# Causal attention with relative position bias followed by a token-shift channel mix

A Trainium2 kernel in raw Bass, and a series of changes to it. Each change is traced through the code, then its result is given.

The kernel walks 32 steps, one per batch and pair of heads, and each step runs 16 slots, one per row of scores. PE makes scores, transposes, the value mix and the projections; DVE adds the bias and finds each row's extreme; ACT does the exponentials; both DVE and ACT empty the two `ps_t` buffers as `EVACUATOR` assigns them. From step 9 on, a finished 128-token tile of an earlier batch also goes through the output projection, two normalizations and the gated channel mix, sharing the PSUM tensor `ps_m` with the next pair's projection chunks. The last batch is finished after the loop in two wide halves. Everything is ordered by hand-counted semaphores; `s_chain` counts 13 per tile.

## The inputs

The reference program's inputs, by name, type and shape:

~~~text
L0_attn_x: float32 [4, 1024, 128]
L0_attn_qkv: float32 [128, 3, 16, 64]
L0_attn_out_w: float32 [16, 64, 128]
L0_attn_rpe_bias: float32 [16, 256]
L0_ffn_W_r: float32 [128, 128]
L0_ffn_W_k: float32 [128, 128]
L0_ffn_W_v: float32 [128, 128]
L0_ffn_mu_r: float32 [128]
L0_ffn_mu_k: float32 [128]
~~~

## The kernel

This version passes the check below. Parts that the changes do not touch are left out, as marked.

~~~python
import concourse.bass as bass
from concourse import mybir
from contextlib import ExitStack
F32 = mybir.dt.float32
F32R = mybir.dt.float32r
ALU = mybir.AluOpType
ACT = mybir.ActivationFunctionType
BATCH, SEQ, C = 4, 1024, 128
HEADS, D, SPAN = 16, 64, 256
P = 128
PAIRS = HEADS // 2
PAIR_STEPS = BATCH * PAIRS
TILES = SEQ // P
GROUP = 4
NEAR = SPAN + P
FAR = SEQ - NEAR
BANK = 512
SHORTEST = 256
MASKED = 30000.0
EPS = 1e-5
SCALE = -(D ** -0.5)
ROWS = [(h, i) for g in range(TILES // GROUP) for h in range(2) for i in range(GROUP * g, GROUP * g + GROUP)]
NROWS = len(ROWS)
LEAD = 4
PSLOTS = 8
def bank_list():
    out = []
    for r, (_, i) in enumerate(ROWS):
        for b0 in range(0, i + 1, 4):
            out.append((r, b0, min(4, i + 1 - b0)))
    return out
def score_at(r):
    if r < NROWS // 2:
        return BANK * (r % 4)
    width = P * (ROWS[r][1] + 1)
    return SEQ * (r % 2) + ((SEQ - width) // 2 if width - BANK < SHORTEST else 0)
def score_end(r):
    return score_at(r) + P * (ROWS[r][1] + 1 if ROWS[r][1] >= GROUP else GROUP)
def rows_since(r):
    return next(k for k in range(1, NROWS)
                if score_at((r - k) % NROWS) < score_end(r) and score_at(r) < score_end((r - k) % NROWS))
BANKS = bank_list()
NBANKS = len(BANKS)
EVACUATOR = "010110010100010101110111"
def evacuated(engine, k):
    return sum(int(c) == engine for c in EVACUATOR[:k + 1])
EVACUATED = [evacuated(engine, NBANKS) for engine in range(2)]
PROJ_SLOTS = (2, 3, 5, 7, 10, 14)
NPROJ = len(PROJ_SLOTS)
OUT_PROJ, LN1_RSTD, LN1 = 0, 1, 2
X1_T, SHIFT = 4, 4
X1_BANK = 4
LATE_SLOT = 8
RK_PROJ, GATE = 9, 11
V_PROJ, LN2_RSTD, LN2 = 12, 15, 15
TILE_MATMULS = (OUT_PROJ, RK_PROJ, V_PROJ)
WIDE = 4
MIX_FAR = (2, 5)
MIX_NEAR = 11
TILE_LAG = PAIRS + 1
CH = 13
INV_READY = (4, 13)
INV_BANK = (5, 21)
def build(nc, x, qkv, out_w, rpe, w_r, w_k, w_v, mu_r, mu_k, out):
    seq_d = nc.dram_tensor("bias_by_distance", (HEADS, 4 * P), F32, kind="Internal").ap()
    toeplitz = bass.AP(seq_d.tensor, 0, [[4 * P, HEADS], [1, P], [1, NEAR]])
    mix_d = nc.dram_tensor("mix_transposed", (PAIR_STEPS, P, SEQ), F32, kind="Internal").ap()
    inv_d = nc.dram_tensor("inverse_sums", (2, 2, 2 * GROUP, P), F32, kind="Internal").ap()
    xt_d = nc.dram_tensor("x_transposed", (BATCH, P, SEQ), F32, kind="Internal").ap()
    x_tiles = x.rearrange("b (t p) c -> p (b t) c", p=P)
# ... lines 71 to 74 left out
    with ExitStack() as ctx:
        def sb(name, shape, dt=F32):
            return ctx.enter_context(nc.sbuf_tensor(name, shape, dt))
        def ps(name, shape):
            return ctx.enter_context(nc.psum_tensor(name, shape, F32))
        def sem(name):
            return ctx.enter_context(nc.semaphore(name))
# ... lines 82 to 182 left out
        def drive(step):
            for n in range(PAIR_STEPS):
                step(n, prev=n > 0, tile_too=n >= TILE_LAG, more=n + 1 < PAIR_STEPS)
        def proj_bank(m, c):
            if m == 0:
                return (ps_m[:, :], ps_o[:, :], ps_s[1][:, 0:512], ps_s[1][:, 512:])[c % 4]
            return ps_m[:, :]
        def chunk_of(m, c):
            return (c % 2, c // 2) if m == 0 else (c // 2, c % 2)
        def q_st(h, n):
            return stacks[n % 2][:, 3 * h, :]
        def k_st(h, n, low_part):
            return stacks[n % 2][:, 3 * h + 1 + low_part, :]
        def columns(w):
            return slice(WIDE * P * w, WIDE * P * (w + 1))
        def rows_ahead(n, more, slot):
            if slot + LEAD < NROWS:
                return [(n, slot + LEAD)]
            return [(n + 1, slot + LEAD - NROWS)] if more else []
        block = ctx.enter_context(nc.Block())
        @block.sync
        def _(sp):
            sp.dma_start(rpe_in, rpe).then_inc(s_in_rpe, 16)
            sp.dma_start(x_in[:, 0:TILES, :], x_tiles[:, 0:TILES, :]).then_inc(s_in_x[0], 16)
            sp.dma_start(w_cur[0][:, :, :], qkv_pairs[0, :, :, :]).then_inc(s_w[0], 16)
            sp.dma_start(x_in[:, TILES:, :], x_tiles[:, TILES:, :]).then_inc(s_in_x[1], 16)
            def stack_q(n, h, done, cols=slice(0, SEQ)):
                own, dst = slice(D * h, D * h + D), q_st(h, n)
                sp.dma_start(dst[0:D, cols].bitcast(F32), q_hi[own, cols].bitcast(F32)).then_inc(done, 16)
                sp.dma_start(dst[D:P, cols].bitcast(F32), q_lo[own, cols].bitcast(F32)).then_inc(done, 16)
            def stack_k(n, h, done, cols=slice(0, SEQ)):
                own = slice(D * h, D * h + D)
                for dst, part in ((k_st(h, n, 0), k_hi), (k_st(h, n, 1), k_lo)):
                    for rows in (slice(0, D), slice(D, P)):
                        sp.dma_start(dst[rows, cols].bitcast(F32), part[own, cols].bitcast(F32)).then_inc(done, 16)
            def load_table(n):
                for h in range(2):
                    sp.dma_start(table[n % 2][:, h, 0:NEAR], toeplitz[n % PAIRS * 2 + h, :, :])\
                        .then_inc(s_table[n % 2][h], 16)
# ... lines 222 to 234 left out
            stack_k(0, 0, s_stack[0], second)
            sp.wait_ge(s_xt, BATCH - 1)
            for b in range(1, BATCH):
                sp.dma_start(xt_d[b, :, :], x_t[b - 1]).then_inc(s_xt_dram, 16)
            def load_weights(m):
                sp.wait_ge(s_proj, NPROJ * (m - 1))
                sp.dma_start(w_cur[m % 2][:, :, :], qkv_pairs[m % PAIRS, :, :, :]).then_inc(s_w[m % 2], 16)
            def load_x_transposed(b):
                sp.wait_ge(s_proj, NPROJ * PAIRS * b)
                if b == 1:
                    sp.wait_ge(s_xt_dram, 16 * (BATCH - 1))
                sp.dma_start(x_cur[:, :], xt_d[b, :, :]).then_inc(s_x, 16)
            def store_mix(n, g):
                sp.wait_ge(s_o, 2 * n + g + 2)
                sp.dma_start(mix_d[n, :, GROUP * P * g:GROUP * P * (g + 1)], mix_sb[g][:, :]).then_inc(s_mix_d[g], 16)
            def store_inverse(n, g):
                sp.wait_ge(s_inv_t[g], n + 1)
                sp.dma_start(inv_d[n % 2, g, :, :], inv_t[g][:, :]).then_inc(s_inv_d[g], 16)
            def spread_inverse(n, g):
                sp.wait_ge(s_inv_d[g], 16 * n + 16)
                if n > 0:
                    sp.wait_ge(s_o, 2 * n + g)
                for h in range(2):
                    sums = inv_d[n % 2, g, GROUP * h:GROUP * h + GROUP, :].rearrange("(a i) q -> a (i q)", a=1)
                    sp.dma_start(inv_all[g][D * h:D * h + D, :], sums.broadcast_to([D, GROUP * P]))\
                        .then_inc(s_inv_all[g], 16)
            def tile_loads(e):
                sp.wait_ge(s_chain, CH * e + 1)
                sp.dma_start(x_res[:, :], x_rows[e * P:e * P + P, :]).then_inc(s_xres, 16)
                for g in range(2):
                    sp.wait_ge(s_mix_d[g], 16 * PAIRS * (e // TILES + 1) + 16)
                tiles = mix_d.rearrange("(b r) d (t s) -> b t d r s", r=PAIRS, s=P)
                sp.dma_start(mix_tile[:, :, :], tiles[e // TILES, e % TILES, :, :, :]).then_inc(s_mixt, 16)
            def tile_store(e):
                sp.wait_ge(s_chain, CH * e + 2 * CH)
                sp.dma_start(out_rows[e * P:e * P + P, :], o_tile[:, :]).then_inc(s_store, 16)
            def load_mix_last(first, end):
                for g in range(2):
                    sp.wait_ge(s_mix_d[g], 16 * (PAIR_STEPS - PAIRS + end) + 16)
                for k in range(first, end):
                    sp.dma_start(mix_last[k], mix_d[PAIR_STEPS - PAIRS + k, :, :]).then_inc(last["mix_loaded"], 16)
            def step(n, prev, tile_too, more):
                if more and n > 0:
                    sp.wait_ge(s_biased, NROWS * n + 2)
# ... lines 279 to 290 left out
                else:
                    sp.wait_ge(s_x, 16 * BATCH)
                    sp.wait_ge(s_proj, NPROJ * PAIR_STEPS)
                    sp.dma_start(x_last, x_tiles[:, TILES * (BATCH - 1):, :]).then_inc(last["x_loaded"], 16)
                    sp.wait_ge(s_biased, NROWS * n + 2)
                    load_mix_last(0, PAIRS - 2)
# ... lines 297 to 315 left out
            spread_inverse(PAIR_STEPS - 1, 1)
            tile_store(PAIR_STEPS - TILE_LAG)
            for w in range(TILES // WIDE):
                sp.wait_ge(last["out"], w + 1)
                sp.dma_start(out.rearrange("b (t p) c -> b p t c", p=P)[BATCH - 1, :, WIDE * w:WIDE * (w + 1), :],
                             o_l[:, WIDE * P * w:WIDE * P * (w + 1)].rearrange("p (t c) -> p t c", c=C))\
                    .then_inc(last["stored"], 16)
            sp.wait_ge(last["stored"], 16 * TILES // WIDE)
            sp.wait_ge(s_store, 16 * (BATCH - 1) * TILES + 16)
        @block.gpsimd
        def _(pool):
            pool.memset(ident[:, :], 0.0).then_inc(s_const, 1)
            pool.wait_ge(s_const, 1)
            pool.affine_select(out=ident[:, :], in_=ident[:, :], compare_op=ALU.not_equal, fill=1.0, base=0,
                               pattern=[[-1, P]], channel_multiplier=1).then_inc(s_const, 1)
            pool.memset(above, 1.0).then_inc(s_const, 1)
            pool.wait_ge(s_const, 3)
            pool.affine_select(out=above, in_=above, compare_op=ALU.is_gt, fill=0.0, base=0,
                               pattern=[[P, 2], [-1, SPAN]], channel_multiplier=1).then_inc(s_const, 1)
            for a in range(2):
                pool.memset(table[a][:, :, NEAR:], 0.0).then_inc(s_zero, 1)
            pool.memset(x1_t[:, 0:1], 0.0).then_inc(s_zero, 1)
            pool.memset(eps[:, :], EPS).then_inc(s_zero, 1)
            pool.memset(one[:, :], 1.0).then_inc(s_zero, 1)
            for w in range(TILES // WIDE):
                cols = columns(w)
                pool.wait_ge(last["relu_k"], w + 1)
                nc.gpsimd.tensor_tensor(k_l[:, cols], k_l[:, cols], k_l[:, cols], ALU.mult)\
                    .then_inc(last["k_squared"], 1)
        @block.scalar
        def _(act):
            nc.scalar.preload_act_table_set("natural_log_exp_and_others")
            for a, w in enumerate((w_r, w_k, w_v)):
                act.dma_start(w_raw[:, a, :], w).then_inc(s_in_w, 16)
            act.dma_start(w_cur[1][:, :, :], qkv_pairs[1, :, :, :]).then_inc(s_w[1], 16)
            for a, m in enumerate((mu_r, mu_k)):
                act.dma_start(mu[:, a:a + 1], m.rearrange("(c a) -> c a", a=1)).then_inc(s_in_mu, 16)
            act.dma_start(wo[:, :, :], wo_pairs).then_inc(s_in_w, 16)
            def copy_x(b):
                act.wait_ge(s_setup_t, b + 2)
                nc.scalar.activation(x_t[b - 1], ps_s[0], ACT.Copy).then_inc(s_xt, 1)
            def project(m, c):
                if c == 0 and m > 0:
                    if m == 1:
                        act.wait_ge(s_first, 96)
                    for h in range(2):
                        act.wait_ge(s_stack[h], 96 * m)
                act.wait_ge(s_proj, NPROJ * m + c + 1)
                if c < 4:
                    which, at = chunk_of(m, c)
                    dst, scale = ((q_hi, SCALE), (k_hi, 1.0))[which]
                    half = slice(512 * at, 512 * at + 512)
                    nc.scalar.activation(dst[:, half], proj_bank(m, c), ACT.Copy, scale=scale).then_inc(s_hi, 1)
                else:
                    half = slice(4 * (c - 4), 4 * (c - 4) + 4)
                    if c == 4 and m >= 2:
                        act.wait_ge(s_pv, 2 * m)
                    nc.scalar.activation(v_pair[m % 2][:, half, :],
                                         proj_bank(m, c).rearrange("p (t d) -> p t d", d=P), ACT.Copy).then_inc(s_v, 1)
            def exps(n, r):
                width = P * (ROWS[r][1] + 1)
                act.wait_ge(s_biased, NROWS * n + r + 3)
                if n > 0 and r % (2 * GROUP) == 0:
                    act.wait_ge(s_inv, 2 * n - 1 + r // (2 * GROUP))
                row = prob[:, r % PSLOTS, 0:width]
                nc.scalar.activation(row, row, ACT.Exp, bias=low[:, r:r + 1], scale=-1.0,
                                     accum_out=total[:, r:r + 1]).then_inc(s_exp, 1)
            def evacuate(n, k, tile_too):
                r, b0, nb = BANKS[k]
                h, i = ROWS[r]
                g = i // GROUP
                act.wait_ge(s_pv, 2 * n + g + 1)
                if n == 0 and r == 3 * GROUP:
                    act.wait_ge(s_xt_dram, 16 * (BATCH - 1))
                act.wait_ge(s_tr, NBANKS * (n + 1) + k + 1)
                if k == X1_BANK and tile_too:
                    at = 1 + (n - TILE_LAG) % TILES * P
                    nc.scalar.activation(x1_t[:, at:at + P], ps_t[k % 2][:, P:2 * P], ACT.Copy).then_inc(s_x1t, 1)
                if k == INV_BANK[1]:
                    if n > 0:
                        act.wait_ge(s_inv_d[1], 16 * n)
                    nc.scalar.activation(inv_t[1][:, :], ps_t[k % 2][0:2 * GROUP, 3 * P:], ACT.Copy).then_inc(s_inv_t[1], 1)
                nc.scalar.activation(pt[h][g][:, b0:b0 + nb, P * (i % GROUP):P * (i % GROUP) + P],
                                     ps_t[k % 2][:, 0:nb * P].rearrange("p (b s) -> p b s", s=P),
                                     ACT.Copy).then_inc(s_ev[1], 1)
            def tile_step(n, slot):
                e = n - TILE_LAG
                for which, at in ((0, LN1_RSTD), (1, LN2_RSTD)):
                    if slot == at:
                        act.wait_ge(s_chain, CH * (e + 1) + (3 if which == 0 else 12))
                        nc.scalar.activation(lnv[:, which:which + 1], mv[:, which, 1:2], ACT.Ln,
                                             bias=eps[:, 0:1]).then_inc(s_ln, 1)
                        act.wait_ge(s_ln, 2 * e + which + 1)
                        nc.scalar.activation(rstd[:, which:which + 1], lnv[:, which:which + 1], ACT.Exp,
                                             scale=-0.5).then_inc(s_rstd, 1)
                if slot == RK_PROJ:
                    act.wait_ge(s_e6, e + 1)
                    nc.scalar.activation(gate, ps_m[:, 0:P], ACT.Exp, scale=-1.0)
                    nc.scalar.activation(k_act[:, :], ps_m[:, P:2 * P], ACT.Relu).then_inc(s_sig, 1)
            act.wait_ge(s_setup_t, 2)
            nc.scalar.activation(x_cur[:, SEQ // 2:], ps_s[0][:, SEQ // 2:], ACT.Copy).then_inc(s_x, 16)
            project(0, 0)
            project(0, 1)
            copy_x(1)
            project(0, 2)
            project(0, 3)
            copy_x(2)
            copy_x(3)
            project(0, 4)
            project(0, 5)
            act.wait_ge(s_zero, 5)
            for r in range(LEAD):
                exps(0, r)
            def step(n, prev, tile_too, more):
                for slot in range(NROWS):
                    if more and slot in PROJ_SLOTS:
                        project(n + 1, PROJ_SLOTS.index(slot))
                    if tile_too:
                        tile_step(n, slot)
                    for k in range(NBANKS):
                        if BANKS[k][0] == slot and EVACUATOR[k] == "1":
                            evacuate(n, k, tile_too)
                    for row in rows_ahead(n, more, slot):
                        exps(*row)
            drive(step)
            def ln_rstd(which, w):
                tiles = slice(WIDE * w, WIDE * (w + 1))
                act.wait_ge(last[f"mv{which + 1}"], w + 1)
                nc.scalar.activation(lnv_l[:, which, tiles], mv_l[:, which, tiles, 1], ACT.Ln, bias=eps[:, 0:1])\
                    .then_inc(last[f"ln{which + 1}"], 1)
                act.wait_ge(last[f"ln{which + 1}"], w + 1)
                nc.scalar.activation(rstd_l[:, which, tiles], lnv_l[:, which, tiles], ACT.Exp, scale=-0.5)\
                    .then_inc(last[f"rstd{which + 1}"], 1)
            def copy_x1(w):
                cols = columns(w)
                act.wait_ge(s_chain, CH * ((BATCH - 1) * TILES) + 6)
                act.wait_ge(last["x1_transposed"], w + 1)
                nc.scalar.activation(x1_t[:, 1 + cols.start:1 + cols.stop], ps_s[1][:, cols], ACT.Copy)\
                    .then_inc(last["x1_t"], 1)
            def relu_and_gate(w):
                cols = columns(w)
                act.wait_ge(last["rk_projected"], w + 1)
                nc.scalar.activation(k_l[:, cols], ps_t[w][:, :], ACT.Relu).then_inc(last["relu_k"], 1)
                nc.scalar.activation(gate_l[:, cols], ps_s[0][:, cols], ACT.Abs).then_inc(last["gate"], 1)
                act.wait_ge(last["gate"], 4 * w + 1)
                nc.scalar.activation(gate_l[:, cols], gate_l[:, cols], ACT.Exp, scale=-1.0).then_inc(last["gate"], 1)
                act.wait_ge(last["gate"], 4 * w + 2)
                nc.scalar.activation(gate_l[:, cols], gate_l[:, cols], ACT.Ln, bias=one[:, 0:1])\
                    .then_inc(last["gate"], 1)
                act.wait_ge(last["log_gate"], w + 1)
                nc.scalar.activation(gate_l[:, cols], gate_l[:, cols], ACT.Exp).then_inc(last["gate"], 1)
            tile_step(PAIR_STEPS, LN1_RSTD)
            ln_rstd(0, 0)
            act.wait_ge(s_e4, 1)
            at = 1 + (TILES - 1) * P
            nc.scalar.activation(x1_t[:, at:at + P], ps_m[:, 0:P], ACT.Copy).then_inc(s_x1t, 1)
            copy_x1(0)
            ln_rstd(0, 1)
# ... lines 474 to 481 left out
        def _(dve):
# ... lines 483 to 498 left out
            def project(m, c):
                dve.wait_ge(s_hi, 4 * m + c + 1)
                which, at = chunk_of(m, c)
                hi, lo, scale = ((q_hi, q_lo, SCALE), (k_hi, k_lo, 1.0))[which]
                half = slice(512 * at, 512 * at + 512)
                nc.vector.scalar_tensor_tensor(out=lo[:, half], in0=proj_bank(m, c), scalar=scale,
                                               in1=hi[:, half].bitcast(F32), op0=ALU.mult, op1=ALU.subtract)\
                    .then_inc(s_lo, 1)
            def bias(n, r):
                h, i = ROWS[r]
                width = P * (i + 1)
                if i % GROUP == 0:
                    dve.wait_ge(s_table[n % 2][h], 16 * (n // 2) + 16)
                before = (r - PSLOTS) % NROWS
                dve.wait_ge(s_tr, NBANKS * (n if before > r else n + 1) + sum(b[0] <= before for b in BANKS))
                dve.wait_ge(s_score, NROWS * n + r + 1)
                nc.vector.tensor_tensor_reduce(prob[:, r % PSLOTS, 0:width],
                                               ps_rows[:, score_at(r):score_at(r) + width],
                                               table[n % 2][:, h, 0:width][:, ::-1], 1.0, 3.0e38, ALU.add, ALU.min,
                                               low[:, r:r + 1]).then_inc(s_biased, 1)
            def invert(n, g):
                rows = slice(2 * GROUP * g, 2 * GROUP * (g + 1))
                dve.wait_ge(s_exp, NROWS * n + 2 * GROUP * (g + 1))
                if n > 0:
                    dve.wait_ge(s_tr, NBANKS * n + INV_BANK[g] + 1)
                nc.vector.reciprocal(inv[:, rows], total[:, rows]).then_inc(s_inv, 1)
            def evacuate(n, k):
                r, b0, nb = BANKS[k]
                h, i = ROWS[r]
                g = i // GROUP
                dve.wait_ge(s_pv, 2 * n + g + 1)
                if n == 0 and r == 3 * GROUP:
                    dve.wait_ge(s_xt_dram, 16 * (BATCH - 1))
                dve.wait_ge(s_tr, NBANKS * (n + 1) + k + 1)
                if k == INV_BANK[0]:
                    if n > 0:
                        dve.wait_ge(s_inv_d[0], 16 * n)
                    nc.vector.tensor_copy(inv_t[0][:, :], ps_t[k % 2][0:2 * GROUP, 3 * P:]).then_inc(s_inv_t[0], 1)
                nc.vector.tensor_copy(pt[h][g][:, b0:b0 + nb, P * (i % GROUP):P * (i % GROUP) + P],
                                      ps_t[k % 2][:, 0:nb * P].rearrange("p (b s) -> p b s", s=P)).then_inc(s_ev[0], 1)
            def store_mix(n, g):
                dve.wait_ge(s_pv, 2 * n + g + 3)
                dve.wait_ge(s_mix_d[g], 16 * n + 16)
                dve.wait_ge(s_inv_all[g], 32 * n + 32)
                nc.vector.tensor_tensor(mix_sb[g][:, :], ps_o[:, :], inv_all[g][:, :], ALU.mult).then_inc(s_o, 1)
            def tile_step(n, slot):
                e = n - TILE_LAG
                def link(ins, k):
                    ins.then_inc(s_chain, 1)
                    dve.wait_ge(s_chain, CH * (e + 1) + k)
                if slot == OUT_PROJ:
                    dve.wait_ge(s_e1, e + 1)
                    dve.wait_ge(s_xres, 16 * e + 16)
                    link(nc.vector.tensor_tensor(y1[:, :], ps_m[:, 0:C], x_res[:, :], ALU.add), 1)
                    link(nc.vector.bn_stats(stats[:, 0, :], y1[:, :]), 2)
                    nc.vector.bn_aggr(mv[:, 0, :], stats[:, 0, :]).then_inc(s_chain, 1)
                if slot == LN1:
                    dve.wait_ge(s_rstd, 2 * e + 1)
                    nc.vector.tensor_scalar(x1[:, :], y1[:, :], mv[:, 0, 0:1], rstd[:, 0:1],
                                            ALU.subtract, ALU.mult).then_inc(s_chain, 1)
                if slot == SHIFT:
                    dve.wait_ge(s_x1t, e + 1)
                    at = e % TILES * P
                    for a in range(2):
                        ins = nc.vector.tensor_scalar(shift[:, a, :], x1_t[:, at:at + P], mu[:, 2 + a:3 + a], None,
                                                      ALU.mult)
                    link(ins, 5)
                    for a, dst in enumerate((xr_t, xk_t)):
                        ins = nc.vector.scalar_tensor_tensor(out=dst[:, :], in0=x1_t[:, 1 + at:1 + at + P], scalar=mu[:, a:a + 1],
                                                             in1=shift[:, a, :], op0=ALU.mult, op1=ALU.add)
                    ins.then_inc(s_chain, 1)
                if slot == RK_PROJ:
                    dve.wait_ge(s_sig, e + 1)
                    nc.vector.tensor_tensor(k_act[:, :], k_act[:, :], k_act[:, :], ALU.mult)
                    nc.vector.tensor_scalar(gate1[:, :], gate, 1.0, None, ALU.add).then_inc(s_chain, 1)
                if slot == GATE:
                    dve.wait_ge(s_chain, CH * (e + 1) + 7)
                    nc.vector.reciprocal(gate, gate1[:, :]).then_inc(s_chain, 1)
                if slot == V_PROJ:
                    dve.wait_ge(s_e8, e + 1)
                    dve.wait_ge(s_chain, CH * (e + 1) + 8)
                    link(nc.vector.tensor_tensor(y2[:, :], ps_m[:, 0:C], gate, ALU.mult), 9)
                    link(nc.vector.tensor_tensor(y3, y2[:, :], x1[:, :], ALU.add), 10)
                    link(nc.vector.bn_stats(stats[:, 1, :], y3), 11)
                    nc.vector.bn_aggr(mv[:, 1, :], stats[:, 1, :]).then_inc(s_chain, 1)
                if slot == LN2:
                    dve.wait_ge(s_rstd, 2 * e + 2)
                    dve.wait_ge(s_store, 16 * e + 16)
                    nc.vector.tensor_scalar(o_tile[:, :], y3, mv[:, 1, 0:1], rstd[:, 1:2],
                                            ALU.subtract, ALU.mult).then_inc(s_chain, 1)
            for c in range(4):
                project(0, c)
            for r in range(LEAD):
                bias(0, r)
            dve.wait_ge(s_wt, 1)
            nc.vector.tensor_copy(w_t[:, :, :], ps_t[0][:, 0:3 * P].rearrange("p (a n) -> p a n", a=3)).then_inc(s_wt, 1)
            dve.wait_ge(s_in_mu, 32)
            nc.vector.tensor_scalar(mu[:, 2:4], mu[:, 0:2], -1.0, 1.0, ALU.mult, ALU.add).then_inc(s_mu, 1)
            def empty_banks(n, slot):
                for k in range(NBANKS):
                    if BANKS[k][0] == slot and EVACUATOR[k] == "0":
                        evacuate(n, k)
            def step(n, prev, tile_too, more):
                for slot in range(NROWS):
                    if slot == LATE_SLOT:
                        empty_banks(n, slot)
                    for row in rows_ahead(n, more, slot):
                        bias(*row)
                    if slot in INV_READY:
                        invert(n, INV_READY.index(slot))
                    if more and slot in PROJ_SLOTS[:4]:
                        project(n + 1, PROJ_SLOTS.index(slot))
                    if slot != LATE_SLOT:
                        empty_banks(n, slot)
                    if prev and slot == MIX_FAR[1] + 1:
                        store_mix(n - 1, 1)
                    if slot == MIX_NEAR + 1:
                        store_mix(n, 0)
                    if tile_too:
                        tile_step(n, slot)
            drive(step)
            def add_residual(w):
                cols = columns(w)
                dve.wait_ge(s_tr, NBANKS * (PAIR_STEPS + 1))
                dve.wait_ge(last["x_loaded"], 16)
                dve.wait_ge(last["out_projected"], w + 1)
                nc.vector.tensor_tensor(y1_l[:, cols], ps_s[0][:, cols], x_cur[:, cols], ALU.add)\
                    .then_inc(last["part1"], 1)
            def each(w):
                return range(WIDE * w, WIDE * (w + 1))
            def norm_stats(which, w, y):
                for t in each(w):
                    ins = nc.vector.bn_stats(stats_l[:, which, t, :], y[:, P * t:P * t + P])
                ins.then_inc(last[f"stats{which + 1}"], 1)
                dve.wait_ge(last[f"stats{which + 1}"], w + 1)
                for t in each(w):
                    ins = nc.vector.bn_aggr(mv_l[:, which, t, :], stats_l[:, which, t, :])
                ins.then_inc(last[f"mv{which + 1}"], 1)
            def normed(which, w, y, dst, done):
                dve.wait_ge(last[f"rstd{which + 1}"], w + 1)
                for t in each(w):
                    ins = nc.vector.tensor_scalar(dst[:, P * t:P * t + P], y[:, P * t:P * t + P],
                                                  mv_l[:, which, t, 0:1], rstd_l[:, which, t:t + 1],
                                                  ALU.subtract, ALU.mult)
                ins.then_inc(done, 1)
# ... lines 644 to 663 left out
            def log_gate(w):
                cols = columns(w)
                dve.wait_ge(last["gate"], 4 * w + 3)
                nc.vector.scalar_tensor_tensor(out=gate_l[:, cols], in0=ps_s[0][:, cols], scalar=0.0,
                                               in1=gate_l[:, cols], op0=ALU.min, op1=ALU.subtract)\
                    .then_inc(last["log_gate"], 1)
            def gated_sum(w):
                cols = columns(w)
                dve.wait_ge(last["v_projected"], w + 1)
                dve.wait_ge(last["gate"], 4 * w + 4)
                nc.vector.tensor_tensor(y1_l[:, cols], ps_s[1][:, cols], gate_l[:, cols], ALU.mult)\
                    .then_inc(last["y2"], 1)
                dve.wait_ge(last["y2"], w + 1)
                nc.vector.tensor_tensor(y3_l[:, cols], y1_l[:, cols], x1_l[:, cols], ALU.add)\
                    .then_inc(last["y3"], 1)
                dve.wait_ge(last["y3"], w + 1)
                norm_stats(1, w, y3_l)
            for slot in sorted({OUT_PROJ, LN1}):
                tile_step(PAIR_STEPS, slot)
            add_residual(0)
            add_last_pair(0)
            normed(0, 0, y1_l, x1_l, last["x1"])
            store_mix(PAIR_STEPS - 1, 1)
            tile_step(PAIR_STEPS, SHIFT)
            shift_tokens(0)
            add_residual(1)
            add_last_pair(1)
            normed(0, 1, y1_l, x1_l, last["x1"])
            for slot in sorted({RK_PROJ, GATE}):
                tile_step(PAIR_STEPS, slot)
            shift_tokens(1)
            log_gate(0)
            tile_step(PAIR_STEPS, V_PROJ)
            gated_sum(0)
            tile_step(PAIR_STEPS, LN2)
            log_gate(1)
            normed(1, 0, y3_l, o_l, last["out"])
            gated_sum(1)
            normed(1, 1, y3_l, o_l, last["out"])
        @block.tensor
        def _(pe):
            pe.wait_ge(s_const, 2)
            pe.wait_ge(s_in_rpe, 16)
            for a in range(2):
                ins = nc.tensor.transpose(ps_t[0][:, HEADS * a:HEADS * a + HEADS],
                                          pt[0][0][0:HEADS, 0, P * a:P * a + P], ident[0:HEADS, 0:HEADS])
            ins.then_inc(s_rpe_t, 1)
            def transpose_x(b, first=0, end=TILES):
                pe.wait_ge(s_in_x[min(b, 1)], 16)
                if b == 1:
# ... lines 714 to 717 left out
                for t in range(first, end):
                    ins = nc.tensor.transpose(ps_s[0][:, P * t:P * t + P], x_in[:, TILES * b + t, :], ident[:, :])
                ins.then_inc(s_setup_t, 1)
            transpose_x(0, 0, GROUP)
# ... lines 722 to 728 left out
            def wait_chunk(m, c):
                if 0 <= c < 4:
                    pe.wait_ge(s_lo, 4 * m + c + 1)
                else:
                    pe.wait_ge(s_v, 2 * m + (c - 3 if c > 0 else 0))
            def wait_tile(e, matmuls):
                if matmuls in (0, 1):
                    pe.wait_ge(s_chain, CH * (e + matmuls) + (9 if matmuls == 0 else 1))
                elif matmuls == 2:
                    pe.wait_ge(s_sig, e + 1)
                else:
                    pe.wait_ge(s_chain, CH * (e + 1) + 9)
            def project(m, c, tile_too):
                if c == 0:
                    pe.wait_ge(s_w[m % 2], 16 * (m // 2) + 16)
                    if m == 0:
                        pe.wait_ge(s_x_first, 1)
                    else:
                        pe.wait_ge(s_x, 16 * (m // PAIRS) + 16)
                if m == 0 and c == 2:
                    pe.wait_ge(s_x, 16)
                if m > 0:
                    wait_chunk(m, c - 1)
                elif c >= 4:
                    wait_chunk(m, c - 4)
                if tile_too:
                    wait_tile(m - 1 - TILE_LAG, sum(at < PROJ_SLOTS[c] for at in TILE_MATMULS))
                if c < 4:
                    which, at = chunk_of(m, c)
                    ins = nc.tensor.matmul(proj_bank(m, c), w_cur[m % 2][:, which, :], x_cur[:, 512 * at:512 * at + 512],
                                           start=True, stop=True)
                else:
                    for t in range(4):
                        at = P * (4 * (c - 4) + t)
                        ins = nc.tensor.matmul(proj_bank(m, c)[:, P * t:P * t + P], x_cur[:, at:at + P], w_cur[m % 2][:, 2, :],
                                               start=True, stop=True)
                ins.then_inc(s_proj, 1)
            def score(n, r):
# ... lines 767 to 782 left out
                ins.then_inc(s_score, 1)
            def transpose(n, r, tile_too):
                pe.wait_ge(s_exp, NROWS * n + r + 1)
                for k in (k for k in range(NBANKS) if BANKS[k][0] == r):
# ... lines 787 to 793 left out
                    if k in INV_BANK:
                        g = INV_BANK.index(k)
                        pe.wait_ge(s_inv, 2 * n + g + 1)
                        ins = nc.tensor.transpose(ps_t[k % 2][0:2 * GROUP, 3 * P:],
                                                  inv[:, 2 * GROUP * g:2 * GROUP * (g + 1)], ident[:, :])
                    if k == X1_BANK and tile_too:
                        pe.wait_ge(s_chain, CH * (n - TILE_LAG + 1) + 4)
                        ins = nc.tensor.transpose(ps_t[k % 2][:, P:2 * P], x1[:, :], ident[:, :])
                    ins.then_inc(s_tr, 1)
            def mix(n, g, first, end):
                if first == 0:
                    pe.wait_ge(s_v, 2 * n + 2)
                    for which in range(2):
                        last_bank = max(k for k in range(NBANKS) if ROWS[BANKS[k][0]][1] < GROUP * (g + 1))
                        pe.wait_ge(s_ev[which], EVACUATED[which] * (n + 1) + evacuated(which, last_bank))
                    pe.wait_ge(s_o, 2 * n + g + 1)
                final = GROUP * (g + 1) - 1
                for j in range(first, end):
                    c0 = P * max(0, j - GROUP * g)
                    for h in range(2):
                        ins = nc.tensor.matmul(ps_o[D * h:D * h + D, c0:], v_pair[n % 2][:, j, D * h:D * h + D],
                                               pt[h][g][:, j, c0:], start=(j == 0), stop=(j == final))
                    if j == final:
                        ins.then_inc(s_pv, 1)
            def tile_step(n, slot, more=False):
                e = n - TILE_LAG
                if more and slot in TILE_MATMULS:
                    wait_chunk(n + 1, sum(at <= slot for at in PROJ_SLOTS) - 1)
                if slot in TILE_MATMULS:
                    wait_tile(e, TILE_MATMULS.index(slot))
                if slot == OUT_PROJ:
                    pe.wait_ge(s_mixt, 16 * e + 16)
                    for p in range(PAIRS):
                        ins = nc.tensor.matmul(ps_m[:, 0:C], mix_tile[:, p, :], wo[:, p, :],
                                               start=(p == 0), stop=(p == PAIRS - 1))
                    ins.then_inc(s_e1, 1)
                if slot == RK_PROJ:
                    pe.wait_ge(s_chain, CH * (e + 1) + 6)
                    nc.tensor.matmul(ps_m[:, 0:P], xr_t[:, :], w_t[:, 0, :], start=True, stop=True)
                    nc.tensor.matmul(ps_m[:, P:2 * P], w_t[:, 1, :], xk_t[:, :], start=True, stop=True)\
                        .then_inc(s_e6, 1)
                if slot == V_PROJ:
                    pe.wait_ge(s_chain, CH * (e + 1) + 7)
                    nc.tensor.matmul(ps_m[:, 0:C], k_act[:, :], w_t[:, 2, :], start=True, stop=True).then_inc(s_e8, 1)
            pe.sem_inc(s_tr, NBANKS)
            pe.sem_inc(s_pv, 2)
# ... lines 840 to 845 left out
            transpose_x(3)
            pe.wait_ge(s_xt, BATCH - 1)
            pe.wait_ge(s_lo, 4)
            for r in range(LEAD):
# ... lines 850 to 856 left out
            pe.wait_ge(s_wt, 2)
            def step(n, prev, tile_too, more):
                for slot in range(NROWS):
                    for row in rows_ahead(n, more, slot):
# ... lines 861 to 872 left out
            def out_project(w):
                for t in range(WIDE * w, WIDE * (w + 1)):
                    for p in range(PAIRS - 1):
                        ins = nc.tensor.matmul(ps_s[0][:, P * t:P * t + P], mix_last[p][:, P * t:P * t + P],
                                               wo[:, p, :], start=(p == 0), stop=(p == PAIRS - 2))
                ins.then_inc(last["out_projected"], 1)
            def project_last_pair(w):
                pe.wait_ge(s_o, 2 * (PAIR_STEPS - 1) + w + 2)
                for t in range(WIDE):
                    ins = nc.tensor.matmul(ps_s[1][:, P * (WIDE * w + t):P * (WIDE * w + t) + P],
                                           mix_sb[w][:, P * t:P * t + P], wo[:, PAIRS - 1, :], start=True, stop=True)
                ins.then_inc(last["pair_projected"], 1)
            def transpose_x1(w):
                pe.wait_ge(last["x1"], w + 1)
                for t in range(WIDE * w, WIDE * (w + 1)):
                    ins = nc.tensor.transpose(ps_s[1][:, P * t:P * t + P], x1_l[:, P * t:P * t + P], ident[:, :])
                ins.then_inc(last["x1_transposed"], 1)
            def project_rk(w):
                if w == 0:
                    for which in range(2):
                        pe.wait_ge(s_ev[which], EVACUATED[which] * (PAIR_STEPS + 1))
                pe.wait_ge(last["xrk"], w + 1)
                for t in range(WIDE * w, WIDE * (w + 1)):
# ... lines 896 to 899 left out
            def project_v(w):
                pe.wait_ge(last["k_squared"], w + 1)
                for t in range(WIDE * w, WIDE * (w + 1)):
                    ins = nc.tensor.matmul(ps_s[1][:, P * t:P * t + P], k_l[:, P * t:P * t + P], w_t[:, 2, :],
                                           start=True, stop=True)
                ins.then_inc(last["v_projected"], 1)
            tile_step(PAIR_STEPS, OUT_PROJ)
            pe.wait_ge(last["mix_loaded"], 16 * (PAIRS - 1))
            pe.wait_ge(s_biased, NROWS * PAIR_STEPS + 2)
            out_project(0)
            project_last_pair(0)
            mix(PAIR_STEPS - 1, 1, 0, TILES)
            wait_tile((BATCH - 1) * TILES - 1, 1)
            pe.wait_ge(s_chain, CH * (BATCH - 1) * TILES + 4)
            nc.tensor.transpose(ps_m[:, 0:P], x1[:, :], ident[:, :]).then_inc(s_e4, 1)
            transpose_x1(0)
            out_project(1)
            project_last_pair(1)
            pe.wait_ge(s_x1t, (BATCH - 1) * TILES)
            tile_step(PAIR_STEPS, RK_PROJ)
            project_rk(0)
# ... lines 921 to 925 left out
_INS = ['L0_attn_x', 'L0_attn_qkv', 'L0_attn_out_w', 'L0_attn_rpe_bias', 'L0_ffn_W_r', 'L0_ffn_W_k', 'L0_ffn_W_v',
        'L0_ffn_mu_r', 'L0_ffn_mu_k']
def kernel(**inputs):
# ... lines 929 to 934 left out
    for name in _INS:
        a = _np.ascontiguousarray(inputs[name])
        arrays[f"in_{name}"] = a
        args.append(nc.dram_tensor(f"in_{name}", a.shape, _mybir.dt.from_np(a.dtype), kind="ExternalInput").ap())
    shape = inputs['L0_attn_x'].shape
    args.append(nc.dram_tensor("out_y", shape, _mybir.dt.float32, kind="ExternalOutput").ap())
# ... lines 941 to 944 left out
~~~

## The check

Each version is built for the chip and then run in the instruction-level simulator with its race detector on. The run must end, and the outputs must be finite and agree with the reference within bounds. A version can fail by a data race (a PSUM bank conflict among them), a semaphore race, a deadlock, NaN or inf, wrong values, a read of memory that it has not written, or a refusal by the build. The simulator fills memory that was never written with NaN and refuses most reads of bytes that still belong to an earlier tile.

## Change 1, to the kernel above

~~~diff
--- before.py
+++ after.py
@@ -45,14 +45,14 @@
 def evacuated(engine, k):
     return sum(int(c) == engine for c in EVACUATOR[:k + 1])
 EVACUATED = [evacuated(engine, NBANKS) for engine in range(2)]
-PROJ_SLOTS = (2, 3, 5, 7, 10, 14)
+PROJ_SLOTS = (2, 3, 5, 7, 10, 15)
 NPROJ = len(PROJ_SLOTS)
 OUT_PROJ, LN1_RSTD, LN1 = 0, 1, 2
 X1_T, SHIFT = 4, 4
 X1_BANK = 4
 LATE_SLOT = 8
 RK_PROJ, GATE = 9, 11
-V_PROJ, LN2_RSTD, LN2 = 12, 15, 15
+V_PROJ, LN2_STATS, LN2_RSTD = 12, 13, 15
 TILE_MATMULS = (OUT_PROJ, RK_PROJ, V_PROJ)
 WIDE = 4
 MIX_FAR = (2, 5)
@@ -337,11 +337,24 @@
             pool.memset(x1_t[:, 0:1], 0.0).then_inc(s_zero, 1)
             pool.memset(eps[:, :], EPS).then_inc(s_zero, 1)
             pool.memset(one[:, :], 1.0).then_inc(s_zero, 1)
-            for w in range(TILES // WIDE):
+            def finish_tile(e):
+                pool.wait_ge(s_chain, CH * (e + 1) + 9)
+                nc.gpsimd.tensor_tensor(y3, y2[:, :], x1[:, :], ALU.add).then_inc(s_chain, 1)
+                pool.wait_ge(s_chain, CH * (e + 1) + 12)
+                pool.wait_ge(s_rstd, 2 * e + 2)
+                pool.wait_ge(s_store, 16 * e + 16)
+                nc.gpsimd.tensor_scalar(o_tile[:, :], y3, mv[:, 1, 0:1], rstd[:, 1:2],
+                                        ALU.subtract, ALU.mult).then_inc(s_chain, 1)
+            def square(w):
                 cols = columns(w)
                 pool.wait_ge(last["relu_k"], w + 1)
                 nc.gpsimd.tensor_tensor(k_l[:, cols], k_l[:, cols], k_l[:, cols], ALU.mult)\
                     .then_inc(last["k_squared"], 1)
+            for e in range((BATCH - 1) * TILES - 1):
+                finish_tile(e)
+            square(0)
+            finish_tile((BATCH - 1) * TILES - 1)
+            square(1)
         @block.scalar
         def _(act):
             nc.scalar.preload_act_table_set("natural_log_exp_and_others")
@@ -430,11 +443,13 @@
                 for slot in range(NROWS):
                     if more and slot in PROJ_SLOTS:
                         project(n + 1, PROJ_SLOTS.index(slot))
-                    if tile_too:
+                    if tile_too and slot != RK_PROJ:
                         tile_step(n, slot)
                     for k in range(NBANKS):
                         if BANKS[k][0] == slot and EVACUATOR[k] == "1":
                             evacuate(n, k, tile_too)
+                    if tile_too and slot + 1 == RK_PROJ:
+                        tile_step(n, RK_PROJ)
                     for row in rows_ahead(n, more, slot):
                         exps(*row)
             drive(step)
@@ -549,6 +564,7 @@
                 if slot == OUT_PROJ:
                     dve.wait_ge(s_e1, e + 1)
                     dve.wait_ge(s_xres, 16 * e + 16)
+                    dve.wait_ge(s_chain, CH * (e + 1))
                     link(nc.vector.tensor_tensor(y1[:, :], ps_m[:, 0:C], x_res[:, :], ALU.add), 1)
                     link(nc.vector.bn_stats(stats[:, 0, :], y1[:, :]), 2)
                     nc.vector.bn_aggr(mv[:, 0, :], stats[:, 0, :]).then_inc(s_chain, 1)
@@ -577,15 +593,11 @@
                 if slot == V_PROJ:
                     dve.wait_ge(s_e8, e + 1)
                     dve.wait_ge(s_chain, CH * (e + 1) + 8)
-                    link(nc.vector.tensor_tensor(y2[:, :], ps_m[:, 0:C], gate, ALU.mult), 9)
-                    link(nc.vector.tensor_tensor(y3, y2[:, :], x1[:, :], ALU.add), 10)
+                    nc.vector.tensor_tensor(y2[:, :], ps_m[:, 0:C], gate, ALU.mult).then_inc(s_chain, 1)
+                if slot == LN2_STATS:
+                    dve.wait_ge(s_chain, CH * (e + 1) + 10)
                     link(nc.vector.bn_stats(stats[:, 1, :], y3), 11)
                     nc.vector.bn_aggr(mv[:, 1, :], stats[:, 1, :]).then_inc(s_chain, 1)
-                if slot == LN2:
-                    dve.wait_ge(s_rstd, 2 * e + 2)
-                    dve.wait_ge(s_store, 16 * e + 16)
-                    nc.vector.tensor_scalar(o_tile[:, :], y3, mv[:, 1, 0:1], rstd[:, 1:2],
-                                            ALU.subtract, ALU.mult).then_inc(s_chain, 1)
             for c in range(4):
                 project(0, c)
             for r in range(LEAD):
@@ -604,6 +616,8 @@
                         empty_banks(n, slot)
                     for row in rows_ahead(n, more, slot):
                         bias(*row)
+                    if tile_too and slot == GATE:
+                        tile_step(n, slot)
                     if slot in INV_READY:
                         invert(n, INV_READY.index(slot))
                     if more and slot in PROJ_SLOTS[:4]:
@@ -614,7 +628,7 @@
                         store_mix(n - 1, 1)
                     if slot == MIX_NEAR + 1:
                         store_mix(n, 0)
-                    if tile_too:
+                    if tile_too and slot != GATE:
                         tile_step(n, slot)
             drive(step)
             def add_residual(w):
@@ -695,7 +709,7 @@
             log_gate(0)
             tile_step(PAIR_STEPS, V_PROJ)
             gated_sum(0)
-            tile_step(PAIR_STEPS, LN2)
+            tile_step(PAIR_STEPS, LN2_STATS)
             log_gate(1)
             normed(1, 0, y3_l, o_l, last["out"])
             gated_sum(1)
@@ -819,6 +833,8 @@
                 e = n - TILE_LAG
                 if more and slot in TILE_MATMULS:
                     wait_chunk(n + 1, sum(at <= slot for at in PROJ_SLOTS) - 1)
+                if n == PAIR_STEPS - 1 and slot == OUT_PROJ:
+                    pe.wait_ge(s_v, 2 * PAIR_STEPS)
                 if slot in TILE_MATMULS:
                     wait_tile(e, TILE_MATMULS.index(slot))
                 if slot == OUT_PROJ:
~~~

This change moves each tile's `y3` sum and `o_tile` normalization from DVE to Pool, and reorders the tile and projection steps, adding waits on `s_chain` and `s_v`. Two things are to be checked: whether `finish_tile` and DVE raise `s_chain` in one fixed order with every count reachable, and whether Pool finishes reading `y3`, `mv` and `rstd` before any of them is rewritten.

Tile `e` begins with `s_chain` at 13(e+1). DVE adds counts 1 to 9, the last with `y2`. Pool waits for `CH * (e + 1) + 9` and adds 10; `LN2_STATS` on DVE waits for 10 and adds 11 and 12; Pool waits for `CH * (e + 1) + 12` and adds 13. The next `OUT_PROJ` waits for that count in `dve.wait_ge(s_chain, CH * (e + 1))`. Each value therefore has one writer. ACT's `LN2_RSTD` waits for count 12, behind chunk 5 in slot 15, which needs count 9; the previous store waits for its own tile's 13. At the end `square(0)` precedes the last `finish_tile`, as `gated_sum(0)` precedes `LN2_STATS` on DVE.

Count 13 comes from the `tensor_scalar` that reads `y3`, `mv[:, 1, 0:1]` and `rstd[:, 1:2]`; by the Trainium skill's GPSIMD Engine Reference it completes only when all eight cores are done. DVE's whole next tile stands behind that count, Pool rewrites `y3` after the next 9, and ACT rewrites `rstd[:, 1:2]` after the next 12. No rewrite overtakes the read.

Verdict: it passes the check.

Result: the version passed the check.

## Change 2, to the kernel above

~~~diff
--- before.py
+++ after.py
@@ -430,11 +430,13 @@
                 for slot in range(NROWS):
                     if more and slot in PROJ_SLOTS:
                         project(n + 1, PROJ_SLOTS.index(slot))
-                    if tile_too:
+                    if tile_too and slot != RK_PROJ:
                         tile_step(n, slot)
                     for k in range(NBANKS):
                         if BANKS[k][0] == slot and EVACUATOR[k] == "1":
                             evacuate(n, k, tile_too)
+                    if tile_too and slot + 1 == RK_PROJ:
+                        tile_step(n, RK_PROJ)
                     for row in rows_ahead(n, more, slot):
                         exps(*row)
             drive(step)
@@ -604,6 +606,8 @@
                         empty_banks(n, slot)
                     for row in rows_ahead(n, more, slot):
                         bias(*row)
+                    if tile_too and slot == GATE:
+                        tile_step(n, slot)
                     if slot in INV_READY:
                         invert(n, INV_READY.index(slot))
                     if more and slot in PROJ_SLOTS[:4]:
@@ -614,7 +618,7 @@
                         store_mix(n - 1, 1)
                     if slot == MIX_NEAR + 1:
                         store_mix(n, 0)
-                    if tile_too:
+                    if tile_too and slot != GATE:
                         tile_step(n, slot)
             drive(step)
             def add_residual(w):
@@ -819,6 +823,8 @@
                 e = n - TILE_LAG
                 if more and slot in TILE_MATMULS:
                     wait_chunk(n + 1, sum(at <= slot for at in PROJ_SLOTS) - 1)
+                if n == PAIR_STEPS - 1 and slot == OUT_PROJ:
+                    pe.wait_ge(s_v, 2 * PAIR_STEPS)
                 if slot in TILE_MATMULS:
                     wait_tile(e, TILE_MATMULS.index(slot))
                 if slot == OUT_PROJ:
~~~

This change runs ACT's `RK_PROJ` step late in the preceding slot and DVE's `GATE` step earlier in its slot, and adds an `s_v` wait on PE. Two things are to be checked: whether PE can raise `s_e6` without any `exps` or `evacuate` that ACT issues after its wait, and whether `gate1` is complete when the moved `GATE` reads it.

ACT's wait for `s_e6` now stands after slot 8's `evacuate` call and ahead of `exps(n, 12)`. Slot 9 has no projection chunk, so `exps(n, 12)` is the one ACT instruction that changed sides. It raises `s_exp` to 16n+13, which `transpose(n, 12)` needs, on the way to the 16n+16 of slot 13's `invert(n, 1)`. Row 12 fills banks 16 and 17; bank 16 reuses `ps_t[0]` from bank 14, which DVE empties in slot 11, behind its slot 9 wait for `s_sig`. Since the kernel above runs to its end with this same wait, PE's `RK_PROJ` matmuls come before row 12's transposes. Their own waits, `s_lo` at 4(n+1)+4 and `s_chain` at 13(e+1)+6, are fed by chunk 3 in slot 7 and `SHIFT` in slot 4.

`gate1` is written in DVE's slot 9 by the `tensor_scalar` that brings `s_chain` to 13(e+1)+7. `GATE` in slot 11 starts with `dve.wait_ge(s_chain, CH * (e + 1) + 7)`, the semaphore that the Trainium skill's VectorE page asks for between a write and a read on that engine.

Verdict: it passes the check.

Result: the version passed the check.

## Change 3, on top of change 2

~~~diff
--- before.py
+++ after.py
@@ -606,8 +606,6 @@
                         empty_banks(n, slot)
                     for row in rows_ahead(n, more, slot):
                         bias(*row)
-                    if tile_too and slot == GATE:
-                        tile_step(n, slot)
                     if slot in INV_READY:
                         invert(n, INV_READY.index(slot))
                     if more and slot in PROJ_SLOTS[:4]:
@@ -618,7 +616,7 @@
                         store_mix(n - 1, 1)
                     if slot == MIX_NEAR + 1:
                         store_mix(n, 0)
-                    if tile_too and slot != GATE:
+                    if tile_too:
                         tile_step(n, slot)
             drive(step)
             def add_residual(w):
~~~

This change returns DVE's `GATE` step to the end of its slot, with the other tile steps. Two things are to be checked: whether the slot's DVE work now ahead of `GATE` can finish without the `reciprocal` into `gate`, and whether `GATE` is still issued once per tile, before `V_PROJ` waits for its count on `s_chain`.

In slot 11 DVE has `bias(n, 15)`, since `rows_ahead` gives row 11 + 4, and then `empty_banks(n, 11)`, where `EVACUATOR` leaves it bank 14. No `invert`, `project` or `store_mix` falls in that slot. `bias(n, 15)` waits for `s_tr` at 24(n+1)+8 and `s_score` at 16n+16. `evacuate(n, 14)` waits for `s_pv` at 2n+2, the mixes of pair n-1, and `s_tr` at 24(n+1)+15. The `reciprocal` raises `s_chain` to 13(e+1)+8, which only DVE's `V_PROJ` awaits. PE's first wait past it is for this tile's count 9, in the chunk at slot 14 and in the next `OUT_PROJ`, after row 15's score in slot 11. The work ahead of `GATE` needs nothing from it.

`if tile_too:` with `tile_step(n, slot)` closes every one of the 16 slots, and the separate early call is gone. Slot 11 thus issues `GATE` once in each step from 9 to 31; the loop over `sorted({RK_PROJ, GATE})` serves the last tile. `V_PROJ` waits for count 8 in slot 12, one slot later on the same queue.

Verdict: it passes the check.

Result: the version passed the check.

## Change 4, on top of change 3

~~~diff
--- before.py
+++ after.py
@@ -45,7 +45,7 @@
 def evacuated(engine, k):
     return sum(int(c) == engine for c in EVACUATOR[:k + 1])
 EVACUATED = [evacuated(engine, NBANKS) for engine in range(2)]
-PROJ_SLOTS = (2, 3, 5, 7, 10, 14)
+PROJ_SLOTS = (2, 3, 5, 7, 10, 15)
 NPROJ = len(PROJ_SLOTS)
 OUT_PROJ, LN1_RSTD, LN1 = 0, 1, 2
 X1_T, SHIFT = 4, 4
@@ -616,7 +616,7 @@
                         store_mix(n - 1, 1)
                     if slot == MIX_NEAR + 1:
                         store_mix(n, 0)
-                    if tile_too:
+                    if tile_too and slot != GATE:
                         tile_step(n, slot)
             drive(step)
             def add_residual(w):
~~~

This change moves the last projection chunk from slot 14 to slot 15 and excludes slot `GATE` from the `tile_step` call in DVE's `step`. Two things are to be checked: whether the last chunk's copy out of `ps_m` precedes the next `OUT_PROJ` matmul there, and whether every `s_chain` count that `V_PROJ` waits for is still produced within `drive`.

With the chunk in slot 15, ACT's `project(n + 1, 5)` brings `s_v` to 2(n+2). PE's `OUT_PROJ` in the following step calls `wait_chunk` with chunk -1, which waits for that same 2(n+2); step 31 has `pe.wait_ge(s_v, 2 * PAIR_STEPS)`. The copy out of `ps_m` precedes the matmuls.

Step 9 is the first with `tile_too`, so e = 0 and `s_chain` starts at 13. `OUT_PROJ` brings it to 16, `LN1` to 17, `SHIFT` to 19 and `RK_PROJ` to 20. Count 21 belongs to `nc.vector.reciprocal(gate, gate1[:, :]).then_inc(s_chain, 1)` under `slot == GATE`. The guard `slot != GATE` skips slot 11, and `step` holds no other call for it. In slot 12 `V_PROJ` executes `dve.wait_ge(s_chain, CH * (e + 1) + 8)`, a wait for 21 with 20 present.

DVE alone raises these counts, and it is the engine waiting. `invert(9, 1)` in slot 13 is never issued, so `s_inv` stays at 19 and PE stops before the transpose of `inv` in bank 21, which needs 20. `bias(10, 1)` is missing too, so ACT stops in `exps(10, 1)`.

Verdict: it deadlocks.

Result: the version deadlocked.

~~~text
DeadlockException: Deadlock detected!
simulate(): machine quiescent with 19 timeline(s) still parked — deadlock:
  core 0 I-11413: parked on DeviceAcquire { device: Engine { engine: PE, component: WAIT_STAGE }, role: OTHER, parts: DeviceParts { mask: 65535, mode: 0 } }
  core 0 I-11413: parked on SemWait { wait: SyncWait { sync_type: semaphore, id: 134, ant_name: Some("inverted"), wait_mode: sem_ge_imm, wait_value: Some(20), wait_reg: None }, receive_overhead_ns: 29 }
  core 0 I-11415: parked on DeviceAcquire { device: Engine { engine: PE, component: WAIT_STAGE }, role: OTHER, parts: DeviceParts { mask: 65535, mode: 0 } }
  core 0 I-11416: parked on DeviceAcquire { device: Engine { engine: PE, component: WAIT_STAGE }, role: OTHER, parts: DeviceParts { mask: 65535, mode: 0 } }
[cut]
~~~

## Change 5, on top of change 1

~~~diff
--- before.py
+++ after.py
@@ -45,7 +45,7 @@
 def evacuated(engine, k):
     return sum(int(c) == engine for c in EVACUATOR[:k + 1])
 EVACUATED = [evacuated(engine, NBANKS) for engine in range(2)]
-PROJ_SLOTS = (2, 3, 5, 7, 10, 15)
+PROJ_SLOTS = (2, 3, 5, 7, 10, 14)
 NPROJ = len(PROJ_SLOTS)
 OUT_PROJ, LN1_RSTD, LN1 = 0, 1, 2
 X1_T, SHIFT = 4, 4
~~~

This change moves the last projection chunk from slot 15 back to slot 14, leaving the Pool `finish_tile` arrangement as it is. Two things are to be checked: whether PE's chunk write to `ps_m` follows DVE's read of the `V_PROJ` result into `y2`, and whether ACT's wait on `s_proj` at slot 14 depends on nothing ACT issues later, such as `LN2_RSTD`.

In PE's `project`, `sum(at < PROJ_SLOTS[c] for at in TILE_MATMULS)` for chunk 5 finds 0, 9 and 12 below 14, which gives 3. `wait_tile` takes its last branch, `pe.wait_ge(s_chain, CH * (e + 1) + 9)`, with e = (n+1)-1-9 = n-9, the tile of the same step. Count 9 is the `y2` product, DVE's read of `ps_m[:, 0:C]`. Pool cannot supply it early: its 10 waits for 9, and its 13 of the previous tile is awaited by DVE's `OUT_PROJ`. The chunk's matmuls follow the read.

ACT's wait in slot 14 is `s_proj` at 6(n+1)+6. The chunk needs count 9 and `s_v` at 2(n+1)+1, from ACT's chunk 4 in slot 10. Count 9 needs `s_e8`, whose matmul needs count 7 and `s_sig`, raised by ACT in slot 8. `LN2_RSTD` in slot 15 feeds, within this tile, only Pool's count 13, which DVE first asks for in the next step's `OUT_PROJ`. Slot 14 depends on nothing that ACT issues later.

Verdict: it passes the check.

Result: the version passed the check.

## Change 6, to the kernel above

~~~diff
--- before.py
+++ after.py
@@ -819,6 +819,8 @@
                 e = n - TILE_LAG
                 if more and slot in TILE_MATMULS:
                     wait_chunk(n + 1, sum(at <= slot for at in PROJ_SLOTS) - 1)
+                if n == PAIR_STEPS - 1 and slot == OUT_PROJ:
+                    pe.wait_ge(s_v, 2 * PAIR_STEPS)
                 if slot in TILE_MATMULS:
                     wait_tile(e, TILE_MATMULS.index(slot))
                 if slot == OUT_PROJ:
~~~

This change makes PE wait for `s_v` to reach `2 * PAIR_STEPS` before the `OUT_PROJ` matmuls of the final step in `drive`. Two things are to be checked: whether ACT's `project` calls bring `s_v` to that count without needing PE work behind the wait, and whether the last read of `ps_m` into `v_pair` is complete before those matmuls overwrite it.

In ACT's `project`, chunks 4 and 5 each end in `.then_inc(s_v, 1)`. Over `m` from 0 to 31 that makes 64, which is `2 * PAIR_STEPS`. The last two come from `project(31, 4)` and `project(31, 5)`, called in slots 10 and 14 of step 30. They wait for `s_proj` at 191 and 192, and chunk 4 for `s_pv` at 62, a count DVE's `store_mix(29, 1)` already needs at slot 6 of that step. In tile steps with `more`, PE's `OUT_PROJ` reaches `wait_chunk` with chunk -1 and waits for `s_v` at 2(n+1), every chunk of pair n. Putting n = 31 into that gives the same 64, and the chunk matmuls that feed it are PE work of step 30, in front of the wait.

For m > 0 `proj_bank` returns `ps_m[:, :]`, and the activation into `v_pair[m % 2]` reads it. By the Trainium skill's PSUM page an increment attached to an engine instruction fires on its completion, so 64 means the last copy has ended. The matmuls into `ps_m[:, 0:C]` follow the wait; `wait_tile(22, 0)` covers the previous `y2` read.

Verdict: it passes the check.

Result: the version passed the check.
